# A change to a kernel

A Trainium2 kernel in raw Bass. Each change is traced through the code before it is run; then its result is given, and at the end why.

## The inputs

The reference program's inputs, by name, type and shape:

~~~text
L0_attn_x: float32 [8, 256, 128]
L0_attn_wave_w: float32 [16, 128]
L0_attn_wave_b: float32 [16]
L0_attn_kernel_w: float32 [512, 128]
L0_attn_kernel_b: float32 [512]
L0_attn_out_w: float32 [128, 128]
L0_ffn_ln_g: float32 [128]
L0_ffn_ln_b: float32 [128]
L0_ffn_abel_w: float32 [128, 128]
L0_ffn_abel_b: float32 [128]
L0_ffn_gate_w_moe: float32 [128, 8]
L0_ffn_gate_b_moe: float32 [8]
L0_ffn_w1: float32 [8, 128, 512]
L0_ffn_b1: float32 [8, 512]
L0_ffn_w2: float32 [8, 512, 128]
L0_ffn_b2: float32 [8, 128]
L0_ffn_gens: float32 [3, 128, 128]
L0_ffn_mix_w: float32 [256, 1]
L0_ffn_mix_b: float32 [1]
L1_attn_qkv_w: float32 [384, 128]
L1_attn_qkv_b: float32 [384]
L1_attn_proj_w: float32 [128, 128]
L1_attn_proj_b: float32 [128]
L1_ffn_Wg: float32 [128, 8]
L1_ffn_W1: float32 [8, 128, 256]
L1_ffn_W2: float32 [8, 128, 256]
L1_ffn_W3: float32 [8, 256, 128]
~~~

## The kernel

This version passes the check below. Parts that the changes do not touch are left out, as marked.

~~~python
from contextlib import ExitStack
import concourse.bass as bass
from concourse import mybir
F32 = mybir.dt.float32
F32R = mybir.dt.float32r
U32 = mybir.dt.uint32
ALU = mybir.AluOpType
ACT = mybir.ActivationFunctionType
AX = mybir.AxisListType.X
P = 128
B, L, C = 8, 256, 128
TOK = B * L
NT = TOK // P
# ... lines 14 to 16 left out
GB = 4
# ... lines 18 to 20 left out
E = 8
DF = 512
HID = 256
NH, HD = 16, 8
# ... lines 25 to 31 left out
def V(nc, own, eng):
    sem, state = own
    def link(ins):
        state[0] += 1
        ins.then_inc(sem, 1)
        eng.wait_ge(sem, state[0])
    return link
def loop_link(sem, eng, it, per):
    state = [0]
    def link(ins):
        state[0] += 1
        ins.then_inc(sem, 1)
        eng.wait_ge(sem, it * per + state[0])
    link.state = state
    return link
def bc(ap, axis, n):
    d = [list(x) for x in ap.ap]
    d.insert(axis, [0, n])
    return bass.AP(ap.tensor, ap.offset, d)
def build(nc, x_tok, x_T, x_conv, kw, kbias, outwT, head_rows, cst, edges, ident_d, ln_gb, abel_w, abel_b, gate_w, gate_b,
          w1, b1, w2, b2, gens, mix_w, mix_b, wqkv, bqkv, wv, bv, proj_w, proj_b, wg, w31, w32, w33, kd, out):
    top = ExitStack()
    def alloc(ctx):
        def sb(name, shape, dt=F32):
            return ctx.enter_context(nc.sbuf_tensor(name, shape, dt))
        def ps(name, shape):
            return ctx.enter_context(nc.psum_tensor(name, shape, F32))
        def sem(name):
            s = ctx.enter_context(nc.semaphore(name))
            if "dve" not in name:
                started.append(s)
            return s
        return sb, ps, sem
    started = []
    def start_at_one(eng):
        for s in started:
            eng.sem_inc(s, 1)
        started.clear()
    with top:
        sb, _, _ = alloc(top)
        ident = sb("ident", [P, P])
        ones_row = sb("ones_row", [1, P])
        eps_t = sb("eps_t", [P, 1])
        sT = sb("sT", [P, TOK])
        rot = sb("rot", [P, P])
        par_ctx = ExitStack()
        psb, _, _ = alloc(par_ctx)
# ... lines 79 to 87 left out
        gsb, _, _ = alloc(gens_ctx)
# ... lines 89 to 106 left out
            def _(sp):
                start_at_one(sp)
                for dst, src in ((kw_s, kw), (kb_s, kbias), (ident, ident_d), (cst_s, cst), (edges_s, edges)):
                    sp.dma_start(dst[:], src).then_inc(loaded, 16)
                with sp.Fori(0, NT // 2) as r:
                    for u in range(2):
                        sp.wait_ge(mm[u], 1 + r)
                        sp.dma_start(xs[u][:], x_conv[bass.ds(r * 2 + u, 1), :, :].rearrange("o c p -> (o c) p"))\
                            .then_inc(x_in[u], 16)
                for m in range(6):
                    sp.dma_start(gs[:, m, :], gens[m]).then_inc(g_in, 16)
                sp.wait_ge(g_in, 1 + 96)
                sp.wait_ge(loaded, 1 + 80)
            @block.tensor
            def _(pe):
                pe.wait_ge(loaded, 1 + 80)
                with pe.Fori(0, NT // 2) as r:
                    for u in range(2):
                        pe.wait_ge(x_in[u], 1 + r * 16 + 16)
                        pe.wait_ge(k_out[u], 1 + r)
                        nc.tensor.matmul(kps[u][:, 0:NK], xs[u][:], kw_s[:, 0:NK], start=True, stop=True)
                        nc.tensor.matmul(wps[u][:, 0:16], xs[u][:], kw_s[:, NK:NK + 16], start=True, stop=True)\
                            .then_inc(mm[u], 1)
            @block.scalar
            def _(act):
                with act.Fori(0, NT // 2) as r:
                    for u in range(2):
                        act.wait_ge(k_out[u], 1 + r + 1)
                        act.dma_start(kd[bass.ds(r * 2 + u, 1), :, :].rearrange("o p n -> (o p) n"), kst[u][:])\
                            .then_inc(k_dma[u], 16)
                act.wait_ge(wave_done, 1 + 1)
                nc.scalar.activation(par[:, FR], wave[:, :, 0:H0], ACT.Sigmoid).then_inc(act_done, 1)
                nc.scalar.activation(par[:, TMP], wave[:, :, H0:], ACT.Tanh).then_inc(act_done, 1)
                for u in range(2):
                    act.wait_ge(k_dma[u], 1 + 8 * 16)
            @block.gpsimd
            def _(pool):
                nc.gpsimd.memset(eps_t[:], EPS)
                nc.gpsimd.memset(ones_row[:], 1.0)
# ... lines 146 to 302 left out
        with ExitStack() as ctx:
# ... lines 304 to 333 left out
            o_ready, o_used, A_ready = sem("o_ready"), sem("o_used"), sem("A_ready")
# ... lines 335 to 337 left out
            def in_turn(eng, tile):
                tile(0, 0, 0, None)
                with eng.Fori(0, R8 - 1) as k:
                    tile(2 * k + 1, k, 1, (2 * k, k, 0))
                    tile(2 * k + 2, k + 1, 0, (2 * k + 1, k, 1))
                tile(NT - 1, R8 - 1, 1, (NT - 2, R8 - 1, 0))
# ... lines 344 to 413 left out
            def _(act):
# ... lines 415 to 429 left out
                def output(n, r, g):
                    act.wait_ge(o_ready, 1 + n + 1)
                    dst = sT[:, g * GB * L:(g + 1) * GB * L].rearrange("p (b a e) -> p b a e", b=GB, e=R8)
                    nc.scalar.copy(dst[:, :, :, bass.ds(r, 1)].rearrange("p b a e -> p b (a e)"),
                                   ops[:, 0:P].rearrange("p (b a) -> p b a", b=GB)).then_inc(o_used, 1)
                def tile(n, r, g, before):
                    act.wait_ge(g_ready, 1 + 2 * n + 1)
                    for h in range(H0):
                        if h == H0 // 2:
                            act.wait_ge(g_ready, 1 + 2 * n + 2)
                        last = nc.scalar.activation(
                            tts[g][:, :, h, :], cls[g][:, :, h, :], ACT.Abs,
                            scale=par[:, F2, bass.ds(n, 1), h:h + 1].rearrange("p a b -> p (a b)"))
# ... lines 443 to 457 left out
            def _(pe):
                pe.wait_ge(owh_set, 1 + 1)
                pe.wait_ge(ld, 1 + 64)
                with pe.Fori(0, R8) as r:
                    for g in range(2):
# ... lines 463 to 485 left out
                        last.then_inc(o_ready, 1)
            @block.vector
            def _(v):
# ... lines 489 to 493 left out
                def tile(n, r, g, before):
# ... lines 495 to 498 left out
                    for half in range(2):
                        heads = slice(half * H0 // 2, (half + 1) * H0 // 2)
# ... lines 501 to 537 left out
                in_turn(v, tile)
                v.wait_ge(o_used, 1 + NT)
                nc.vector.tensor_tensor(sT[:], XT[:], sT[:], ALU.subtract)
        par_ctx.close()
# ... lines 542 to 550 stand in the diff
            ins = nc.vector.bn_stats(stats[:, t, :], src[:, t, :])
        link(ins)
        one = lambda k: stats[:, 0:count, k:k + 1]
        link(nc.vector.tensor_tensor(mv[:, 0:count, 0:1], one(1), one(4), ALU.add))
        link(nc.vector.tensor_tensor(one(0), one(1), one(4), ALU.subtract))
        link(nc.vector.tensor_tensor(one(2), one(2), one(5), ALU.add))
        link(nc.vector.scalar_tensor_tensor(one(0), one(0), C / 4.0, one(0), ALU.mult, ALU.mult))
        link(nc.vector.tensor_scalar(mv[:, 0:count, 0:1], mv[:, 0:count, 0:1], 0.5, None, ALU.mult))
# ... lines 559 to 561 left out
        for t in range(count):
            ins = nc.vector.tensor_scalar(dst[:, t, :], src[:, t, :], mv[:, t, 0:1], std[:, t:t + 1],
                                          ALU.subtract, ALU.mult)
            if done is not None and (t + 1) % (count // parts) == 0:
                ins.then_inc(done, 1)
        if done is None:
            link(ins)
    def route_link(link, v, lg_ps, lg, m8, i8, i8f, dd, wd, it8, exp_go, exp_done, bias=None):
# ... lines 570 to 573 left out
        for t in range(NT):
            ins = nc.vector.max(m8[:, t, :], lg[:, t, :])
        link(ins)
        for t in range(NT):
            ins = nc.vector.max_index(i8[:, t, :], m8[:, t, :], lg[:, t, :])
        link(ins)
        link(nc.vector.tensor_copy(i8f[:], i8[:, :, 0:2]))
        nc.vector.tensor_tensor(dd[:, :, 0:1], m8[:, :, 1:2], m8[:, :, 0:1], ALU.subtract).then_inc(exp_go, 1)
# ... lines 582 to 585 left out
        for t in range(NT):
            nc.vector.tensor_scalar(wd[:, t, :], it8[:], i8f[:, t, 0:1], dd[:, t, 1:2], ALU.is_equal, ALU.mult)
            last = nc.vector.tensor_scalar(lg[:, t, :], it8[:], i8f[:, t, 1:2], dd[:, t, 0:1],
                                           ALU.is_equal, ALU.mult)
        link(last)
        link(nc.vector.tensor_tensor(wd[:], wd[:], lg[:], ALU.add))
    flat2 = lambda ap: ap.rearrange("p a b -> p (a b)")
    sb, _, _ = alloc(top)
    wqk = sb("wqk", [P, 2, 4, P])
    bqk = sb("bqk", [P, 2, 4])
# ... lines 596 to 602 stand in the diff
        sb, ps, sem = alloc(ctx)
        w1s = sb("w1s", [P, E, DF])
        w2s = sb("w2s", [P, E, 4, C])
# ... lines 606 to 652 left out
        block = ctx.enter_context(nc.Block())
        @block.sync
        def _(sp):
            start_at_one(sp)
            for dst, src in ((w1s[:], w1.rearrange("e d f -> d e f")),
                             (w2s[:], w2.rearrange("e (k f) d -> f e k d", f=P)),
                             (b1s[:], b1), (b2s[:], b2), (aw[:], abel_w), (abr[:], abel_b), (gw[:], gate_w),
                             (gbr[:], gate_b), (gb[:], ln_gb), (mixs[:].rearrange("p a c -> p (a c)"), mix_w),
                             (mb[:], mix_b)):
                sp.dma_start(dst, src).then_inc(wl, 16)
# ... lines 663 to 669 stand in the diff
        @block.gpsimd
        def _(pool):
            nc.gpsimd.iota(it8[:], pattern=[[1, E]], base=0, channel_multiplier=0,
                           allow_small_or_imprecise_dtypes=True).then_inc(wl_iota, 1)
            pool.wait_ge(wl, 1 + 176)
            pool.wait_ge(w_high, 1 + 1)
            nc.gpsimd.tensor_tensor(flat2(w1l[:]), flat2(w1s[:]), flat2(w1h[:]).bitcast(F32), ALU.subtract)\
                .then_inc(w_low, 1)
            for b in range(NT // TC):
                part = slice(b * CH, (b + 1) * CH)
                pool.wait_ge(x_high, 1 + b + 1)
                nc.gpsimd.tensor_tensor(xnl[:, part], xnT[:, part], xnh[:, part].bitcast(F32), ALU.subtract)\
                    .then_inc(x_low, 1)
        bank = lambda t: wide[:, t // TC, (t % TC) * P:(t % TC + 1) * P]
        chunks = wide[:].rearrange("p b (t c) -> p (b t) c", t=TC)
        @block.tensor
        def _(pe):
# ... lines 687 to 757 left out
        def _(act):
# ... lines 759 to 766 left out
            for b in range(NT // TC):
                act.wait_ge(xn_ready, 1 + b + 1)
                nc.scalar.copy(xnh[:, b * CH:(b + 1) * CH], xnT[:, b * CH:(b + 1) * CH]).then_inc(x_high, 1)
            act.wait_ge(exp_go, 1 + 1)
            nc.scalar.activation(dd[:, :, 0:1], dd[:, :, 0:1], ACT.Exp).then_inc(exp_done, 1)
            for b in range(NT // TC):
                act.wait_ge(ab_ready, 1 + b + 1)
                nc.scalar.activation(flat2(abel[:, b * TC:(b + 1) * TC, :]), wide[:, b, :], ACT.Gelu).then_inc(ab_act, 1)
# ... lines 775 to 784 left out
            for b in range(NT // TC):
                nc.scalar.copy(wT[:, b * CH:(b + 1) * CH], wide[0:E, b, :]).then_inc(wT_ready, 1)
            for b in range(NT // TC):
                act.wait_ge(tp_m, 1 + b + 1)
                nc.scalar.copy(moeT[:, b * CH:(b + 1) * CH], wide[:, b, :]).then_inc(moeT_ready, 1)
            act.wait_ge(z_go, 1 + 1)
            nc.scalar.activation(z[:, :, 0:1], z[:, :, 0:1], ACT.Exp, scale=-1.0).then_inc(z_done, 1)
            root(2)
            for b in range(NT // TC):
                act.wait_ge(tp_y, 1 + b + 1)
                nc.scalar.copy(xT_all[:, b * CH:(b + 1) * CH], wide[:, b, :]).then_inc(x2T_done, 1)
            act.wait_ge(x2T_done, 1 + NT // TC)
        @block.vector
        def _(v):
# ... lines 799 to 805 left out
            for b in range(NT // TC):
                v.wait_ge(tp_x, 1 + b + 1)
                nc.vector.tensor_scalar(xnT[:, b * CH:(b + 1) * CH], wide[:, b, :], gb[:, 0:1], gb[:, 1:2],
                                        ALU.mult, ALU.add).then_inc(xn_ready, 1)
# ... lines 810 to 814 left out
            with v.Fori(0, TOK // CH) as q:
                linked = loop_link(dve_loop, v, q, E * (TC - 1))
                for e in range(E):
                    v.wait_ge(e_ready, 1 + q * E + e + 1)
                    for t in range(TC):
# ... lines 820 to 823 left out
                        if e == 0:
                            ins = nc.vector.tensor_scalar(acc, part, weight, None, ALU.mult)
                        else:
                            ins = nc.vector.scalar_tensor_tensor(acc, part, weight, acc, ALU.mult, ALU.add)
                        if t < TC - 1:
                            linked(ins)
                        else:
                            ins.then_inc(e_used, 1)
# ... lines 832 to 849 left out
            for t in range(NT):
                ins = nc.vector.scalar_tensor_tensor(xh[:, t, :], nona[:, t, :], z[:, t, 1:2], x1[:, t, :],
                                                     ALU.mult, ALU.add)
            link(ins)
            norm_link(link, v, xh, xs_all, mv, stats, std, sqrt_go, sqrt_done, 2, NT, x2_ready)
    sb, _, _ = alloc(top)
    wgs = sb("wgs", [P, E])
    wa = sb("wa", [P, E, HID])
    wb = sb("wb", [P, E, HID])
    wc = sb("wc", [P, E, 2, C])
# ... lines 860 to 1103 stand in the diff
        xc = sb("xc", [P, TOK])
        xch, xcl = sb("xch", [P, TOK], F32R), sb("xcl", [P, TOK], F32R)
        lg = sb("lg6", [P, NT, E])
        m8 = sb("m86", [P, NT, 8])
# ... lines 1108 to 1125 left out
        S = {k: sem(k) for k in names}
        block = ctx.enter_context(nc.Block())
        @block.sync
        def _(sp):
            start_at_one(sp)
            for b in range(NT // TC):
                sp.wait_ge(S["y_ready6"], 1 + b + 1)
                sp.dma_start(out[b * CH:(b + 1) * CH, :].rearrange("(t p) c -> p t c", p=P),
                             y[:, b * TC:(b + 1) * TC, :]).then_inc(S["stored"], 16)
            sp.wait_ge(S["stored"], 1 + 16 * (NT // TC))
        @block.gpsimd
        def _(pool):
            nc.gpsimd.iota(it8[:], pattern=[[1, E]], base=0, channel_multiplier=0,
                           allow_small_or_imprecise_dtypes=True).then_inc(S["it8_set"], 1)
            for b in range(NT // TC):
                part = slice(b * CH, (b + 1) * CH)
                pool.wait_ge(S["x_high6"], 1 + b + 1)
                nc.gpsimd.tensor_tensor(xcl[:, part], xc[:, part], xch[:, part].bitcast(F32), ALU.subtract)\
                    .then_inc(S["x_low6"], 1)
        @block.tensor
        def _(pe):
# ... lines 1147 to 1158 left out
            with pe.Fori(0, TOK // CH) as q:
                def up(e):
                    for k in range(2):
                        pe.wait_ge(S["hid_done"], 1 + q * 16 + 2 * e + k - 1) if e + k >= 1 else \
                            pe.wait_ge(S["hid_done"], 1 + q * 16)
                        for dst, high, low, ready in ((h_ps[k], wah, wal, S["h_ready6"]),
# ... lines 1165 to 1168 left out
                            last.then_inc(ready, 1)
# ... lines 1170 to 1183 left out
        def _(act):
# ... lines 1185 to 1190 left out
            for b in range(NT // TC):
                act.wait_ge(S["staged6"], 1 + b + 1)
                nc.scalar.copy(xch[:, b * CH:(b + 1) * CH], xc[:, b * CH:(b + 1) * CH]).then_inc(S["x_high6"], 1)
# ... lines 1194 to 1204 left out
        def _(v):
# ... lines 1206 to 1215 left out
            with v.Fori(0, TOK // CH) as q:
# ... lines 1217 to 1226 left out
                def combine(e):
                    v.wait_ge(S["e_ready6"], 1 + q * E + e + 1)
                    for t in range(TC):
                        tile = bass.ds(q * TC + t, 1)
                        acc = moe[:, tile, :].rearrange("p a c -> p (a c)")
                        ins = nc.vector.scalar_tensor_tensor(acc, eo[e % 2][:, t * C:(t + 1) * C],
# ... lines 1233 to 1236 left out
                        else:
                            ins.then_inc(S["e_used6"], 1)
# ... lines 1239 to 1245 left out
def kernel(**inputs):
# ... lines 1247 to 1252 left out
    ar = {}
# ... lines 1254 to 1287 left out
    wqk = np.zeros((C, 2, 4, 4, 32), f32)
    bqk = np.zeros((4, 32, 2, 4), f32)
    for k in range(3):
        wqk[..., k * HD:(k + 1) * HD] = wq
        bqk[:, k * HD:(k + 1) * HD] = bq
    bqk[:, 3 * HD:3 * HD + 2, 1, :] = 1.0
    lo = np.zeros((4, 32, 2), f32)
    lo[:, HD:2 * HD, 0] = lo[:, 3 * HD + 1, 0] = lo[:, 2 * HD:3 * HD, 1] = 1.0
# ... lines 1296 to 1302 stand in the diff
    args, arrays = {}, {}
    for name, arr in ar.items():
        arrays[f"in_{name}"] = np.ascontiguousarray(arr)
        args[name] = nc.dram_tensor(f"in_{name}", arr.shape, F32, kind="ExternalInput").ap()
# ... lines 1307 to 1311 left out
~~~

## The check

Each version is built for the chip and then run in the instruction-level simulator with its race detector on. The run must end, and the outputs must be finite and agree with the reference within bounds. A version can fail by a data race, a semaphore race, a deadlock, NaN or inf, wrong values, a read of memory that it has not written, or a refusal by the build. The simulator fills memory that was never written with NaN and refuses most reads of bytes that still belong to an earlier tile. The race detector takes semaphore waits and drains, with what follows from them, as order. Queue order serves between TensorE's matmuls and transposes, except in the row-tile case below; on another engine it does not order a compute instruction's write after an earlier compute instruction's read, whatever the distance. It also counts as data races, when nothing orders them, two engines on one PSUM bank and 32-partition quadrant, reads included; two matmuls from different row tiles of one tiling mode into one bank and quadrant; and two Pool instructions in which different Q7 cores both read or both write the same 16 partitions, the cores being counted from each operand's start partition. A wait on an engine's compute instruction covers its earlier compute instructions. Most reads of SBUF or PSUM bytes last written under another tensor's name are refused, padding included.

## Change 1, to the kernel above

~~~diff
--- before.py
+++ after.py
@@ -542,9 +542,9 @@
         sb, _, _ = alloc(top)
         xs_all = sb("xs_all", [P, NT, P])
         xT_all = sb("xT_all", [P, TOK])
-        return finish(nc, top, alloc, start_at_one, ident, ones_row, eps_t, sT, rot, xs_all, xT_all, ln_gb, abel_w, abel_b, gate_w, gate_b,
+        return finish(nc, top, alloc, start_at_one, started, ident, ones_row, eps_t, sT, rot, xs_all, xT_all, ln_gb, abel_w, abel_b, gate_w, gate_b,
                       w1, b1, w2, b2, mix_w, mix_b, wqkv, bqkv, wv, bv, proj_w, proj_b, wg, w31, w32, w33, out)
-def finish(nc, top, alloc, start_at_one, ident, ones_row, eps_t, sT, rot, xs_all, xT_all, ln_gb, abel_w, abel_b, gate_w, gate_b,
+def finish(nc, top, alloc, start_at_one, started, ident, ones_row, eps_t, sT, rot, xs_all, xT_all, ln_gb, abel_w, abel_b, gate_w, gate_b,
            w1, b1, w2, b2, mix_w, mix_b, wqkv, bqkv, wv, bv, proj_w, proj_b, wg, w31, w32, w33, out):
     def norm_link(link, v, src, dst, mv, stats, std, sqrt_go, sqrt_done, n, count, done=None, parts=1):
         for t in range(count):
@@ -596,7 +596,7 @@
     lo_bias = sb("lo_bias", [P, 2, 4])
     lo_row = sb("lo_row", [P, 2])
     wvs = sb("wvs", [P, C])
-    bvr = sb("bvr", [1, C])
+    bvc = sb("bvc", [P, 1])
     pw = sb("pw", [P, C])
     pbr = sb("pbr", [1, C])
     with ExitStack() as ctx:
@@ -663,7 +663,7 @@
             for dst, src in ((wqk[:].rearrange("p a b c -> p (a b c)"), wqkv),
                              (bqk[:].rearrange("p a b -> p (a b)"), bqkv[:, 0:8]),
                              (lo_bias[:].rearrange("p a b -> p (a b)"), bqkv[:, 8:16]), (lo_row[:], bqkv[:, 16:18]),
-                             (wvs[:], wv), (bvr[:], bv), (pw[:], proj_w), (pbr[:], proj_b)):
+                             (wvs[:], wv), (bvc[:], bv), (pw[:], proj_w), (pbr[:], proj_b)):
                 sp.dma_start(dst, src).then_inc(weights_in, 16)
             sp.wait_ge(weights_in, 1 + 128)
             sp.wait_ge(wl, 1 + 176)
@@ -860,244 +860,370 @@
     wah, wal, wbh, wbl = (sb(k, [P, E, HID], F32R) for k in ("wah", "wal", "wbh", "wbl"))
     with ExitStack() as ctx:
         sb, ps, sem = alloc(ctx)
-        xb = sb("xb", [P, L])
         hi = [sb(f"hi{u}", [P, 2, L], F32R) for u in range(2)]
-        qf = [sb(f"qf{u}", [P, 4, L], F32R) for u in range(2)]
-        kf = [sb(f"kf{u}", [P, 4, L], F32R) for u in range(2)]
-        va = [sb(f"va{u}", [P, 2, NH, 32]) for u in range(2)]
+        qf = [sb(f"qf{u}", [P, 4, L], F32R) for u in range(3)]
+        kf = [sb(f"kf{u}", [P, 4, L], F32R) for u in range(3)]
+        va = [sb(f"va{u}", [P, 2, NH, 32]) for u in range(3)]
         mx = sb("mx", [P, 2, NH])
         mxx = sb("mxx", [P, 2, 4, 4, 32])
-        pt = [sb(f"pt{u}", [P, 2, L]) for u in range(4)]
-        os_ = sb("os_", [P, 2, 512])
+        pt = [sb(f"pt{u}", [P, 2, L]) for u in range(8)]
+        os_ = [sb(f"os{u}", [P, 2, 512]) for u in range(2)]
         o = sb("o", [P, 2, C])
         den = sb("den", [P, 2, NH])
         oT = sb("oT", [P, L])
-        qk_ps = [ps(f"qk_ps{u}", [P, 512]) for u in range(2)]
+        bv_all = sb("bv_all", [P, P])
+        add_row = sb("add_row", [P, C])
+        x_ps = [ps(f"x_ps{u}", [P, 512]) for u in range(2)]
         s_ps = [ps(f"s_ps{u}", [P, 512]) for u in range(2)]
         st_ps = [ps(f"st_ps{u}", [P, 512]) for u in range(2)]
         o_ps = [ps(f"o_ps{u}", [P, 512]) for u in range(2)]
-        v_ps, tail_ps = s_ps
-        staged, ffn1_in, ffn1_high = sem("staged5"), sem("ffn1_in"), sem("ffn1_high")
+        ffn1_in, ffn1_high = sem("ffn1_in"), sem("ffn1_high")
         proj_ready, hi_ready, proj_used = sem("proj_ready"), sem("hi_ready"), sem("proj_used")
-        v_ready, v_used, s_ready, s_used, max_ready = (sem(k) for k in ("v_ready", "v_used", "s_ready", "s_used",
-                                                                         "max_ready"))
-        st_ready, p_ready, pv_ready = sem("st_ready"), sem("p_ready"), sem("pv_ready")
-        o_ready, ot_ready, oT_done, pj_ready, pj_used = (sem(k) for k in ("o_ready5", "ot_ready", "oT_done",
-                                                                          "pj_ready", "pj_used"))
-        os_ready, ob_ready = sem("os_ready"), sem("ob_ready")
-        dve, pool_set = sem("dve5"), sem("pool_set")
-        begun5 = sem("begun5")
+        v_ready, v_used, s_ready, s_used = (sem(k) for k in ("v_ready", "v_used", "s_ready", "s_used"))
+        max_set, max_ready, max_added = (sem(k) for k in ("max_set", "max_ready", "max_added"))
+        st_ready, p_ready, pv_ready, os_ready = (sem(k) for k in ("st_ready", "p_ready", "pv_ready", "os_ready"))
+        ob_ready, o_ready, ot_ready, oT_done, pj_ready, pj_used = (
+            sem(k) for k in ("ob_ready", "o_ready5", "ot_ready", "oT_done", "pj_ready", "pj_used"))
+        bv_set, row_ready, row_used, row_added = (sem(k) for k in ("bv_set", "row_ready", "row_used", "row_added"))
+        dve, va_set = sem("dve5"), sem("va_set")
         block = ctx.enter_context(nc.Block())
+        started.clear()
         SCALE = float(HD) ** -0.5
-        PJ = 6
-        def in_turn(eng, batch):
-            batch(0, 0, None)
-            with eng.Fori(0, B // 2 - 1) as k:
-                batch(2 * k + 1, 1, 2 * k)
-                batch(2 * k + 2, 0, 2 * k + 1)
-            batch(B - 1, 1, B - 2)
-            batch(None, 0, B - 1)
+        STEPS = NH // 2
+        ROUNDS = B + 2
+        whole = range(B)
+        def later(s):
+            return s ^ 1
         @block.sync
         def _(sp):
-            start_at_one(sp)
             for dst, src in ((wgs[:], wg), (wa[:], w31.rearrange("e d f -> d e f")),
                              (wb[:], w32.rearrange("e d f -> d e f")),
                              (wc[:], w33.rearrange("e (k f) d -> f e k d", f=P))):
                 sp.dma_start(dst, src).then_inc(ffn1_in, 16)
-            sp.wait_ge(ffn1_in, 1 + 64)
+            sp.wait_ge(ffn1_in, 64)
         @block.gpsimd
         def _(pool):
-            nc.gpsimd.memset(mxx[:].rearrange("p t g s c -> p (t g s c)"), 0.0)
-            for u in range(2):
-                nc.gpsimd.memset(va[u][:].rearrange("p t h d -> p (t h d)"), 0.0).then_inc(pool_set, 1)
-            pool.wait_ge(pool_set, 1 + 2)
-            for u in range(2):
-                nc.gpsimd.memset(va[u][:, :, :, HD:HD + 1], 1.0).then_inc(pool_set, 1)
-            with pool.Fori(0, B) as b:
-                pool.wait_ge(proj_ready, 1 + PJ * b)
-                nc.gpsimd.tensor_copy(xb[:], xT_all[:, bass.ds(b * L, L)]).then_inc(staged, 1)
-            pool.wait_ge(ffn1_in, 1 + 64)
-            for high, whole in ((wah, wa), (wbh, wb)):
-                last = nc.gpsimd.tensor_copy(flat2(high[:]), flat2(whole[:]))
+            nc.gpsimd.memset(bv_all[:], 1.0).then_inc(bv_set, 1)
+            pool.wait_ge(bv_set, 1)
+            nc.gpsimd.tensor_scalar(bv_all[:], bv_all[:], bvc[:], None, ALU.mult).then_inc(bv_set, 1)
+            for u in range(3):
+                nc.gpsimd.memset(va[u][:].rearrange("p t h d -> p (t h d)"), 0.0).then_inc(va_set, 1)
+            nc.gpsimd.memset(mxx[:].rearrange("p t g s c -> p (t g s c)"), 0.0).then_inc(va_set, 1)
+            pool.wait_ge(va_set, 4)
+            for u in range(3):
+                nc.gpsimd.memset(va[u][:, :, :, HD:HD + 1], 1.0).then_inc(va_set, 1)
+            pool.wait_ge(row_used, 1)
+            nc.gpsimd.tensor_tensor(xs_all[:], xs_all[:], bc(add_row[:], 1, NT), ALU.add).then_inc(row_added, 1)
+            pool.wait_ge(ffn1_in, 64)
+            for high, full in ((wah, wa), (wbh, wb)):
+                last = nc.gpsimd.tensor_copy(flat2(high[:]), flat2(full[:]))
             last.then_inc(ffn1_high, 1)
-            pool.wait_ge(ffn1_high, 1 + 1)
-            for low, high, whole in ((wal, wah, wa), (wbl, wbh, wb)):
-                nc.gpsimd.tensor_tensor(flat2(low[:]), flat2(whole[:]), flat2(high[:]).bitcast(F32), ALU.subtract)
+            pool.wait_ge(ffn1_high, 1)
+            for low, high, full in ((wal, wah, wa), (wbl, wbh, wb)):
+                nc.gpsimd.tensor_tensor(flat2(low[:]), flat2(full[:]), flat2(high[:]).bitcast(F32), ALU.subtract)
         @block.tensor
         def _(pe):
-            pe.wait_ge(begun5, 1)
-            def project(b, i, which, pair, waits=True):
-                pe.wait_ge(proj_used, PJ * b + i) if waits else None
+            def project(b, which, pair, x):
+                for j in range(2):
+                    last = nc.tensor.matmul(x_ps[x][:, j * L:(j + 1) * L], wqk[:, which, 2 * pair + j, :],
+                                            xT_all[:, b * L:(b + 1) * L], start=True, stop=True)
+                last.then_inc(proj_ready, 1)
+            def value_rows(b, x):
+                for t in range(2):
+                    last = nc.tensor.matmul(x_ps[x][:, t * C:(t + 1) * C], xT_all[:, b * L + t * P:b * L + (t + 1) * P],
+                                            wvs[:], start=True, stop=True)
+                last.then_inc(v_ready, 1)
+            def scores(i, s):
+                sb_, tb = i, i - 1
+                if sb_ in whole:
+                    if s % 4 == 0:
+                        pe.wait_ge(proj_used, 4 * sb_ + 4)
+                    n = 16 * sb_ + 2 * s
+                    if n >= 2:
+                        pe.wait_ge(s_used, n)
+                if tb in whole:
+                    if s % 4 == 0:
+                        pe.wait_ge(max_added, 2 * tb + s // 4 + 1)
+                    m = 16 * tb + 2 * s
+                    if m >= 2:
+                        pe.wait_ge(p_ready, m)
+                for t in range(2):
+                    if sb_ in whole:
+                        for k in range(2):
+                            h = 2 * s + k
+                            rows = slice(32 * (h % 4), 32 * (h % 4) + 32)
+                            last = nc.tensor.matmul(s_ps[k][:, t * L:(t + 1) * L],
+                                                    qf[sb_ % 3][rows, h // 4, t * P:(t + 1) * P],
+                                                    kf[sb_ % 3][rows, h // 4, :], start=True, stop=True,
+                                                    tile_position=(32 * (h % 4), 0))
+                            if t == 1:
+                                last.then_inc(s_ready, 1)
+                    if tb in whole:
+                        for k in range(2):
+                            h = 2 * later(s) + k
+                            rows = slice(32 * (h % 4), 32 * (h % 4) + 32)
+                            last = nc.tensor.matmul(st_ps[k][:, t * L:(t + 1) * L],
+                                                    kf[tb % 3][rows, h // 4, t * P:(t + 1) * P],
+                                                    qf[tb % 3][rows, h // 4, :], start=True, stop=True,
+                                                    tile_position=(32 * (h % 4), 0))
+                            if t == 1:
+                                last.then_inc(st_ready, 1)
+            def values(b, g):
+                if b not in whole:
+                    return
+                pe.wait_ge(p_ready, 16 * b + 4 * g + 4)
+                if g == 0:
+                    pe.wait_ge(v_used, b + 1)
+                if g % 2 == 0 and b > 0:
+                    pe.wait_ge(os_ready, 2 * (b - 1) + g // 2 + 1)
+                for tk in range(2):
+                    for r in range(4):
+                        h = 4 * g + r
+                        last = nc.tensor.matmul(o_ps[g // 2][32 * r:32 * r + 32, (g % 2) * L:(g % 2 + 1) * L],
+                                                va[b % 3][:, tk, h, :], pt[h % 8][:, tk, :],
+                                                start=(tk == 0), stop=(tk == 1), tile_position=(0, 32 * r))
+                last.then_inc(pv_ready, 1)
+            def maxima(b, half, x):
+                pe.wait_ge(max_set, 2 * b + half + 1)
+                for j in range(2):
+                    for t in range(2):
+                        last = nc.tensor.transpose(x_ps[x][:, j * L + t * P:j * L + (t + 1) * P],
+                                                   mxx[:, t, 2 * half + j].rearrange("p s c -> p (s c)"), ident[:])
+                last.then_inc(max_ready, 1)
+            def by_token(b, t, x):
+                pe.wait_ge(os_ready, 2 * b + 2)
+                for g in range(4):
+                    last = nc.tensor.transpose(x_ps[x][:, g * P:(g + 1) * P],
+                                               os_[b % 2][:, g // 2, (g % 2) * L + t * P:(g % 2) * L + (t + 1) * P],
+                                               ident[:])
+                last.then_inc(ob_ready, 1)
+            pe.wait_ge(bv_set, 2)
+            nc.tensor.matmul(x_ps[0][:, 0:C], bv_all[:], pw[:], start=True, stop=False)
+            nc.tensor.matmul(x_ps[0][:, 0:C], ones_row[:], pbr[:], start=False, stop=True).then_inc(row_ready, 1)
+            project(0, 1, 0, 1)
+            pe.wait_ge(row_used, 1)
+            project(0, 1, 1, 0)
+            pe.wait_ge(proj_used, 1)
+            project(0, 0, 0, 1)
+            pe.wait_ge(proj_used, 2)
+            project(0, 0, 1, 0)
+            pe.wait_ge(proj_used, 3)
+            value_rows(0, 1)
+            for i in range(ROUNDS):
+                scores(i, 0)
+                values(i - 2, 3)
+                if i - 1 in whole:
+                    pe.wait_ge(proj_used, 4 * i)
+                    if i >= 2:
+                        pe.wait_ge(pj_used, i - 2)
+                    maxima(i - 1, 1, 0)
+                scores(i, 1)
+                if i + 1 in whole:
+                    pe.wait_ge(proj_used, 4 * i + 4)
+                    pe.wait_ge(v_used, i + 1)
+                    project(i + 1, 1, 0, 1)
+                scores(i, 2)
+                values(i - 1, 0)
+                if i + 1 in whole:
+                    if i >= 1:
+                        pe.wait_ge(max_added, 2 * i)
+                    else:
+                        pe.wait_ge(proj_used, 4)
+                    value_rows(i + 1, 0)
+                scores(i, 3)
+                if i - 2 in whole:
+                    if i + 1 in whole:
+                        pe.wait_ge(proj_used, 4 * i + 5)
+                        pe.wait_ge(v_used, i + 2)
+                    elif i - 1 in whole:
+                        pe.wait_ge(max_added, 2 * i)
+                    pe.wait_ge(proj_used, 4 * min(i + 1, B))
+                    by_token(i - 2, 0, 0)
+                    by_token(i - 2, 1, 1)
+                scores(i, 4)
+                values(i - 1, 1)
+                if i in whole:
+                    if i - 2 in whole:
+                        pe.wait_ge(o_ready, 2 * (i - 2) + 2)
+                    if i + 1 in whole:
+                        pe.wait_ge(proj_used, 4 * i + 5)
+                    maxima(i, 0, 1)
+                if i + 1 in whole:
+                    if i - 2 in whole:
+                        pe.wait_ge(o_ready, 2 * (i - 2) + 2)
+                    pe.wait_ge(v_used, i + 2)
+                    project(i + 1, 1, 1, 0)
+                scores(i, 5)
+                if i + 1 in whole:
+                    pe.wait_ge(max_added, 2 * i + 1)
+                    project(i + 1, 0, 0, 1)
+                if i - 2 in whole:
+                    pe.wait_ge(o_ready, 2 * (i - 2) + 2)
+                    if i + 1 in whole:
+                        pe.wait_ge(proj_used, 4 * i + 6)
+                    for t in range(2):
+                        last = nc.tensor.transpose(x_ps[0][:, t * P:(t + 1) * P], o[:, t, :], ident[:])
+                    last.then_inc(ot_ready, 1)
+                scores(i, 6)
+                values(i - 1, 2)
+                if i + 1 in whole:
+                    pe.wait_ge(proj_used, 4 * i + 7)
+                    project(i + 1, 0, 1, 1)
+                if i - 2 in whole:
+                    pe.wait_ge(oT_done, i - 1)
+                    for t in range(2):
+                        last = nc.tensor.matmul(x_ps[0][:, t * C:(t + 1) * C], oT[:, t * P:(t + 1) * P], pw[:],
+                                                start=True, stop=True)
+                    last.then_inc(pj_ready, 1)
+                scores(i, 7)
+        @block.scalar
+        def _(act):
+            def high(n, which, pair):
+                act.wait_ge(proj_ready, n + 1)
+                if n >= 2:
+                    act.wait_ge(proj_used, n - 1)
                 for j in range(2):
                     g = 2 * pair + j
-                    last = nc.tensor.matmul(qk_ps[i % 2][:, j * L:(j + 1) * L], wqk[:, which, g, :], xb[:],
-                                            start=True, stop=(i < 4))
-                    if i >= 4:
-                        for t in range(2):
-                            last = nc.tensor.matmul(qk_ps[i % 2][:, j * L + t * P:j * L + (t + 1) * P],
-                                                    mxx[:, t, g, :, :].rearrange("p s c -> p (s c)"), ident[:],
-                                                    start=False, stop=(t == 1))
-                last.then_inc(proj_ready, 1)
-            def scores(b, u, h, out_ps, stat, mov, ready):
-                rows = slice(32 * (h % 4), 32 * (h % 4) + 32)
-                for t in range(2):
-                    last = nc.tensor.matmul(out_ps[h % 2][:, t * L:(t + 1) * L],
-                                            stat[u][rows, h // 4, t * P:(t + 1) * P], mov[u][rows, h // 4, :],
-                                            start=True, stop=True, tile_position=(32 * (h % 4), 0))
-                last.then_inc(ready, 1)
-            def values(b, u, h):
-                pe.wait_ge(p_ready, 1 + 16 * b + h + 1)
-                if h == 0:
-                    pe.wait_ge(os_ready, 1 + b)
-                slot = slice(32 * (h % 4), 32 * (h % 4) + 32)
-                g = h // 4
-                for tk in range(2):
-                    last = nc.tensor.matmul(o_ps[g // 2][slot, (g % 2) * L:(g % 2 + 1) * L], va[u][:, tk, h, :],
-                                            pt[h % 4][:, tk, :], start=(tk == 0), stop=(tk == 1),
-                                            tile_position=(0, 32 * (h % 4)))
-                last.then_inc(pv_ready, 1)
-            def batch(b, u, before):
-                if b is not None:
-                    pe.wait_ge(staged, 1 + b + 1)
-                    if before is not None:
-                        pe.wait_ge(o_ready, 1 + before)
-                    for i, (which, pair) in enumerate(((1, 0), (1, 1), (0, 0), (0, 1))):
-                        project(b, i, which, pair, before is not None or i >= 2)
-                    if before is not None:
-                        pe.wait_ge(s_used, 1 + 16 * b)
-                    for t in range(2):
-                        nc.tensor.matmul(v_ps[:, t * C:(t + 1) * C], xb[:, t * P:(t + 1) * P], wvs[:],
-                                         start=True, stop=False)
-                        last = nc.tensor.matmul(v_ps[:, t * C:(t + 1) * C], ones_row[:], bvr[:],
-                                                start=False, stop=True)
-                    last.then_inc(v_ready, 1)
-                if before is not None:
-                    pe.wait_ge(proj_used, 1 + PJ * before + PJ)
-                for h in range(NH + 2):
-                    if before is not None and h < NH:
-                        if h >= 2:
-                            pe.wait_ge(p_ready, 1 + 16 * before + h - 1)
-                        scores(before, 1 - u, h, st_ps, kf, qf, st_ready)
-                    if b is not None and h < NH:
-                        if h == 0:
-                            pe.wait_ge(proj_used, 1 + PJ * b + 4)
-                            pe.wait_ge(v_used, 1 + b + 1)
-                        if h == 1 and before is not None:
-                            pe.wait_ge(pj_used, 1 + before)
-                        if h >= 2:
-                            pe.wait_ge(s_used, 1 + 16 * b + h - 1)
-                        scores(b, u, h, s_ps, qf, kf, s_ready)
-                    if before is not None and h >= 2:
-                        values(before, 1 - u, h - 2)
-                if b is not None:
-                    pe.wait_ge(max_ready, 1 + b + 1)
-                    project(b, 4, 0, 0)
-                    project(b, 5, 0, 1)
-                if before is not None:
-                    pe.wait_ge(os_ready, 1 + before + 1)
-                    if b is not None:
-                        pe.wait_ge(proj_used, 1 + PJ * b + 6)
-                    for t in range(2):
-                        for g in range(4):
-                            last = nc.tensor.transpose(qk_ps[t][:, g * P:(g + 1) * P],
-                                                       os_[:, g // 2, (g % 2) * L + t * P:(g % 2) * L + (t + 1) * P],
-                                                       ident[:])
-                    last.then_inc(ob_ready, 1)
-                    pe.wait_ge(o_ready, 1 + before + 1)
-                    for t in range(2):
-                        last = nc.tensor.transpose(tail_ps[:, t * P:(t + 1) * P], o[:, t, :], ident[:])
-                    last.then_inc(ot_ready, 1)
-                    pe.wait_ge(oT_done, 1 + before + 1)
-                    for t in range(2):
-                        nc.tensor.matmul(tail_ps[:, L + t * C:L + (t + 1) * C], oT[:, t * P:(t + 1) * P], pw[:],
-                                         start=True, stop=False)
-                        last = nc.tensor.matmul(tail_ps[:, L + t * C:L + (t + 1) * C], ones_row[:], pbr[:],
-                                                start=False, stop=True)
-                    last.then_inc(pj_ready, 1)
-            in_turn(pe, batch)
-        @block.scalar
-        def _(act):
-            act.wait_ge(begun5, 1)
-            def high(b, i, which, pair):
-                act.wait_ge(proj_ready, 1 + PJ * b + i + 1)
+                    last = nc.scalar.activation(hi[n % 2][:, j, :], x_ps[(n + 1) % 2][:, j * L:(j + 1) * L] if n < 4
+                                                else x_ps[0 if n % 4 == 1 else 1][:, j * L:(j + 1) * L], ACT.Identity,
+                                                bias=lo_bias[:, which, g:g + 1], scale=lo_row[:, which:which + 1])
+                last.then_inc(hi_ready, 1)
+            def value_rows(b, x):
+                act.wait_ge(v_ready, b + 1)
+                nc.scalar.copy(va[b % 3][:, :, :, 0:HD], x_ps[x][:, 0:2 * C].rearrange("p (t h d) -> p t h d", t=2, h=NH))\
+                    .then_inc(v_used, 1)
+            def powers(b, s):
+                if b not in whole:
+                    return
+                for k in range(2):
+                    h = 2 * later(s) + k
+                    act.wait_ge(st_ready, 16 * b + 2 * s + k + 1)
+                    done = 4 * b + h // 4 - 1
+                    if done >= 1:
+                        act.wait_ge(pv_ready, done)
+                    nc.scalar.activation(pt[h % 8][:].rearrange("p t q -> p (t q)"), st_ps[k][:], ACT.Exp, scale=SCALE)\
+                        .then_inc(p_ready, 1)
+            def outputs(b, j):
+                if b not in whole:
+                    return
+                act.wait_ge(pv_ready, 4 * b + 2 * j + 2)
+                if b >= 2:
+                    act.wait_ge(ob_ready, 2 * (b - 2) + 2)
+                nc.scalar.copy(os_[b % 2][:, j, :], o_ps[j][:]).then_inc(os_ready, 1)
+            act.wait_ge(va_set, 7)
+            act.wait_ge(row_ready, 1)
+            nc.scalar.copy(add_row[:], x_ps[0][:, 0:C]).then_inc(row_used, 1)
+            high(0, 1, 0)
+            high(1, 1, 1)
+            high(2, 0, 0)
+            high(3, 0, 1)
+            value_rows(0, 1)
+            for i in range(ROUNDS):
+                powers(i - 1, 0)
+                powers(i - 1, 1)
+                outputs(i - 2, 1)
+                powers(i - 1, 2)
+                if i + 1 in whole:
+                    high(4 * i + 4, 1, 0)
+                    value_rows(i + 1, 0)
+                powers(i - 1, 3)
+                powers(i - 1, 4)
+                powers(i - 1, 5)
+                outputs(i - 1, 0)
+                if i + 1 in whole:
+                    high(4 * i + 5, 1, 1)
+                powers(i - 1, 6)
+                if i + 1 in whole:
+                    high(4 * i + 6, 0, 0)
+                if i - 2 in whole:
+                    act.wait_ge(ot_ready, i - 1)
+                    nc.scalar.copy(oT[:], x_ps[0][:, 0:L]).then_inc(oT_done, 1)
+                powers(i - 1, 7)
+                if i + 1 in whole:
+                    high(4 * i + 7, 0, 1)
+        @block.vector
+        def _(v):
+            link = V(nc, (dve, [0]), v)
+            def split(n, which, pair):
+                v.wait_ge(hi_ready, n + 1)
+                dst = (qf, kf)[which][(n // 4) % 3]
+                x = (n + 1) % 2 if n < 4 else (0 if n % 4 == 1 else 1)
                 for j in range(2):
                     g = 2 * pair + j
-                    last = nc.scalar.activation(hi[i % 2][:, j, :], qk_ps[i % 2][:, j * L:(j + 1) * L], ACT.Identity,
-                                                bias=lo_bias[:, which, g:g + 1], scale=lo_row[:, which:which + 1])
-                last.then_inc(hi_ready, 1)
-            def batch(b, u, before):
-                if b is not None:
-                    for i, (which, pair) in enumerate(((1, 0), (1, 1), (0, 0), (0, 1))):
-                        high(b, i, which, pair)
-                if before is not None:
-                    for h in range(NH):
-                        act.wait_ge(st_ready, 1 + 16 * before + h + 1)
-                        if h >= 4:
-                            act.wait_ge(pv_ready, 1 + 16 * before + h - 3)
-                        nc.scalar.activation(pt[h % 4][:].rearrange("p t q -> p (t q)"), st_ps[h % 2][:],
-                                             ACT.Exp, scale=SCALE).then_inc(p_ready, 1)
-                    act.wait_ge(pv_ready, 1 + 16 * before + 16)
-                    for j in range(2):
-                        last = nc.scalar.copy(os_[:, j, :], o_ps[j][:])
-                    last.then_inc(os_ready, 1)
-                if b is not None:
-                    high(b, 4, 0, 0)
-                    high(b, 5, 0, 1)
-            in_turn(act, batch)
-        @block.vector
-        def _(v):
-            v.wait_ge(begun5, 1)
-            v.wait_ge(pool_set, 1 + 4)
-            def split(b, i, u, which, pair):
-                v.wait_ge(hi_ready, 1 + PJ * b + i + 1)
-                dst = (qf, kf)[which][u]
-                for j in range(2):
-                    g = 2 * pair + j
-                    last = nc.vector.scalar_tensor_tensor(dst[:, g, :], qk_ps[i % 2][:, j * L:(j + 1) * L],
-                                                          bqk[:, which, g:g + 1], hi[i % 2][:, j, :].bitcast(F32),
+                    last = nc.vector.scalar_tensor_tensor(dst[:, g, :], x_ps[x][:, j * L:(j + 1) * L],
+                                                          bqk[:, which, g:g + 1], hi[n % 2][:, j, :].bitcast(F32),
                                                           ALU.add, ALU.subtract)
                 last.then_inc(proj_used, 1)
-            def batch(b, u, before):
-                if b is not None:
-                    for i, (which, pair) in enumerate(((1, 0), (1, 1), (0, 0), (0, 1))):
-                        split(b, i, u, which, pair)
-                    v.wait_ge(v_ready, 1 + b + 1)
-                    nc.vector.tensor_copy(va[u][:, :, :, 0:HD],
-                                          v_ps[:, 0:2 * C].rearrange("p (t h d) -> p t h d", t=2, h=NH))\
-                        .then_inc(v_used, 1)
-                    for h in range(NH):
-                        v.wait_ge(s_ready, 1 + 16 * b + h + 1)
-                        nc.vector.tensor_reduce(mx[:, :, h:h + 1], s_ps[h % 2][:].rearrange("p (t k) -> p t k", t=2),
-                                                AX, ALU.max).then_inc(s_used, 1)
-                    v.wait_ge(s_used, 1 + 16 * b + 16)
-                    for t in range(2):
-                        for c in range(2):
-                            last = nc.vector.tensor_scalar(
-                                mxx[:, t, :, :, 3 * HD + c:3 * HD + c + 1].rearrange("p g s c -> p (g s) c"),
-                                bc(mx[:, t, :], 2, 1), -1.0, None, ALU.mult)
-                    last.then_inc(max_ready, 1)
-                if b is not None:
-                    split(b, 4, u, 0, 0)
-                    split(b, 5, u, 0, 1)
-                if before is not None:
-                    v.wait_ge(ob_ready, 1 + before + 1)
-                    link = loop_link(dve, v, before, 1)
-                    heads = [qk_ps[t][:].rearrange("p (h d) -> p h d", h=NH) for t in range(2)]
-                    for t in range(2):
-                        ins = nc.vector.reciprocal(den[:, t, :],
-                                                   heads[t][:, :, HD:HD + 1].rearrange("p h d -> p (h d)"))
-                    link(ins)
-                    for t in range(2):
-                        last = nc.vector.tensor_tensor(o[:, t, :].rearrange("p (h d) -> p h d", h=NH),
-                                                       heads[t][:, :, 0:HD], bc(den[:, t, :], 2, HD), ALU.mult)
-                    last.then_inc(o_ready, 1)
-                    v.wait_ge(ot_ready, 1 + before + 1)
-                    nc.vector.tensor_copy(oT[:], tail_ps[:, 0:L]).then_inc(oT_done, 1)
-                    v.wait_ge(pj_ready, 1 + before + 1)
-                    x2 = xs_all[:, bass.ds(before * 2, 2), :]
-                    nc.vector.tensor_tensor(x2, tail_ps[:, L:L + 2 * C].rearrange("p (t c) -> p t c", t=2), x2, ALU.add)\
+            def largest(b, s):
+                if b not in whole:
+                    return
+                for k in range(2):
+                    h = 2 * s + k
+                    v.wait_ge(s_ready, 16 * b + h + 1)
+                    nc.vector.tensor_reduce(mx[:, :, h:h + 1], s_ps[k][:].rearrange("p (t k) -> p t k", t=2),
+                                            AX, ALU.max).then_inc(s_used, 1)
+            def negated(b, half):
+                if b not in whole:
+                    return
+                v.wait_ge(s_used, 16 * b + 8 * half + 8)
+                m = mx[:, :, 8 * half:8 * half + 8]
+                cols = mxx[:, :, 2 * half:2 * half + 2].rearrange("p t g s c -> p t (g s) c")
+                top_, rest = (cols[:, :, :, 3 * HD + c:3 * HD + c + 1].rearrange("p t h c -> p t (h c)") for c in range(2))
+                link(nc.vector.tensor_scalar(top_.bitcast(F32R), m, -1.0, None, ALU.mult))
+                nc.vector.scalar_tensor_tensor(rest, m, -1.0, top_, ALU.mult, ALU.subtract).then_inc(max_set, 1)
+            def add_maxima(b, half, x):
+                if b not in whole:
+                    return
+                v.wait_ge(max_ready, 2 * b + half + 1)
+                q = qf[b % 3][:, 2 * half:2 * half + 2, :].rearrange("p g q -> p (g q)")
+                nc.vector.tensor_tensor(q, x_ps[x][:], q.bitcast(F32), ALU.add).then_inc(max_added, 1)
+            def averaged(b):
+                if b not in whole:
+                    return
+                heads = [x_ps[t][:].rearrange("p (h d) -> p h d", h=NH) for t in range(2)]
+                if b >= 1:
+                    v.wait_ge(ot_ready, b)
+                for t in range(2):
+                    v.wait_ge(ob_ready, 2 * b + t + 1)
+                    ins = nc.vector.reciprocal(den[:, t, :], heads[t][:, :, HD:HD + 1].rearrange("p h d -> p (h d)"))
+                link(ins)
+                for t in range(2):
+                    nc.vector.tensor_tensor(o[:, t, :].rearrange("p (h d) -> p h d", h=NH), heads[t][:, :, 0:HD],
+                                            bc(den[:, t, :], 2, HD), ALU.mult).then_inc(o_ready, 1)
+            v.wait_ge(va_set, 4)
+            split(0, 1, 0)
+            split(1, 1, 1)
+            split(2, 0, 0)
+            split(3, 0, 1)
+            for i in range(ROUNDS):
+                largest(i, 0)
+                largest(i, 1)
+                add_maxima(i - 1, 1, 0)
+                largest(i, 2)
+                if i + 1 in whole:
+                    split(4 * i + 4, 1, 0)
+                largest(i, 3)
+                negated(i, 0)
+                averaged(i - 2)
+                largest(i, 4)
+                largest(i, 5)
+                add_maxima(i, 0, 1)
+                if i + 1 in whole:
+                    split(4 * i + 5, 1, 1)
+                largest(i, 6)
+                if i + 1 in whole:
+                    split(4 * i + 6, 0, 0)
+                largest(i, 7)
+                if i + 1 in whole:
+                    split(4 * i + 7, 0, 1)
+                if i - 2 in whole:
+                    v.wait_ge(row_added, 1)
+                    v.wait_ge(pj_ready, i - 1)
+                    x2 = xs_all[:, 2 * (i - 2):2 * (i - 2) + 2, :]
+                    nc.vector.tensor_tensor(x2, x_ps[0][:, 0:2 * C].rearrange("p (t c) -> p t c", t=2), x2, ALU.add)\
                         .then_inc(pj_used, 1)
-            in_turn(v, batch)
+                negated(i, 1)
+            v.wait_ge(row_added, 1)
     with ExitStack() as ctx:
         sb, ps, sem = alloc(ctx)
         it8 = sb("it86", [P, E])
@@ -1296,7 +1422,7 @@
     lo_bias = np.where(lo[..., None] > 0, bqk, f32(0))
     ar["wqkv"] = wqk.reshape(C, 2 * 4 * P)
     ar["bqkv"] = np.concatenate([bqk.reshape(P, 8), lo_bias.reshape(P, 8), lo.reshape(P, 2)], axis=1)
-    ar["wv"], ar["bv"] = a["L1_attn_qkv_w"][2 * C:].T, a["L1_attn_qkv_b"][2 * C:].reshape(1, C)
+    ar["wv"], ar["bv"] = a["L1_attn_qkv_w"][2 * C:].T, a["L1_attn_qkv_b"][2 * C:].reshape(C, 1)
     ar["proj_w"], ar["proj_b"] = a["L1_attn_proj_w"].T, a["L1_attn_proj_b"].reshape(1, C)
     ar["wg"], ar["w31"], ar["w32"], ar["w33"] = (a[f"L1_ffn_{k}"] for k in ("Wg", "W1", "W2", "W3"))
     nc = bacc.Bacc("TRN2", target_bir_lowering=False, num_devices=1)
~~~

### Trace

1. The hunks, in order.
 - `finish` gains the argument `started`.
 - `bvr [1, C]` becomes `bvc [P, 1]`. Its DMA line and the host reshape to `(C, 1)` follow.
 - Attention buffers: `qf`, `kf`, `va` go to three slots, `pt` to eight, `os_` to two. `xb` goes. `bv_all` and `add_row` are new.
 - PSUM: `x_ps`, `s_ps`, `st_ps`, `o_ps`, two banks each, eight in all. `qk_ps` and the aliases `v_ps`, `tail_ps` go.
 - Semaphores: `staged`, `begun5`, `pool_set` go. `max_set`, `max_added`, `bv_set`, `row_*`, `va_set` come. `start_at_one(sp)` is gone from this block, so all of them start at 0, and `started.clear()` takes them off the list that the last context's `start_at_one` raises.
 - All five engine programs are rewritten as an unrolled loop over `ROUNDS` = 10.

2. Do the semaphore bases agree? `started.clear()` empties the list after this context's `sem` calls, and `start_at_one(sp)` is gone from this block. The waits lost their `1 +`. The list is cleared in place, so the last context's `sem` calls fill the same list again and its own `start_at_one` serves it. One wait reads 0, `pe.wait_ge(pj_used, i - 2)` at i = 2; it is met at once. Bases agree.

3. Is the bias folding right? `bv_all[p, m] = bv[p]`, so the first matmul gives sum over p of bv[p]·pw[p, c] in every row. `ones_row` and `pbr` add the projection bias. Softmax weights sum to 1, so adding this row to every token of `xs_all` is equivalent. ACT writes `add_row` and raises `row_used`; Pool waits on it, adds, raises `row_added`; DVE waits `row_added` before touching `xs_all`. `bvc` is filled in the earlier block under `weights_in` 1 + 128. Pool's `memset` and `tensor_scalar` on `bv_all` are separated by `bv_set` 1. Sound.

4. Is the maximum put in correctly? `top_` is -m rounded to F32R, `rest` is -m - `top_`, in columns 24 and 25 of each 32-block. The transposes bring them to rows 24 and 25, and `add_maxima` adds them to `qf`, zero there. `kf` holds 1.0 in those rows. `mxx` zeros come from the fourth `va_set`, which DVE awaits. Values agree.

5. Row tiles in the score banks: `s_ps[0]` takes head 0 at row tile 0, then head 2 at row tile 64. Queue order does not serve across row tiles. At s = 1, `pe.wait_ge(s_used, 16 * sb_ + 2)` waits for both reductions, each behind `s_ready`. For `st_ps`, `p_ready` m plays the same part: step s runs heads 2(s^1) and 2(s^1)+1, and after s steps ACT has made 2s increments. Closed.

6. `pt[h % 8]`: head h overwrites head h-8, whose group is h//4 - 2, so 4b + h//4 - 1 increments of `pv_ready` are needed. That is `done`. Group g needs `p_ready` 16b+4g+4, and pairs swap inside a group of four, so the count is exact. `os_[b % 2]` is guarded by `ob_ready` 2(b-2)+2. `o_ps[j]` reuse is guarded by `os_ready` 2(b-1)+g//2+1. Closed.

7. Now `x_ps`, which many users share. In a middle round, i = 4, bank 0 goes to: `maxima(3, 1, 0)`, `value_rows(5, 0)`, `by_token(2, 0, 0)`, `project(5, 1, 1, 0)`, the `o` transposes, the projection of batch 2. Guards in that order: `pj_used` 2 (batch 1's add), `max_added` 8, `v_used` 6, `o_ready` 6, `proj_used` 22, `oT_done` 3. Each covers the previous reader.
 Bank 1: `project(5, 1, 0, 1)` behind `proj_used` 20; `by_token(2, 1, 1)` behind `proj_used` 21; `maxima(4, 0, 1)` behind `o_ready` 6; `project(5, 0, 0, 1)` behind `max_added` 9; `project(5, 0, 1, 1)` behind `proj_used` 23. Closed.

8. First rounds. i = 0: `value_rows(1, 0)` waits `proj_used` 4, and bank 0's earlier user is n = 3. i = 1: `maxima(0, 1, 0)` follows `scores(1, 0)`, which waited `proj_used` 8. Closed.

9. Last rounds: does every reuse of bank 0 keep its guard? The only wait on `pj_used` in PE's program stands inside `if i - 1 in whole:`.
 At i = 8, i-1 = 7 is in range: `pj_used` 6 covers batch 5's add. Round 8 then runs `by_token(6, ...)` and, later, batch 6's projection into `x_ps[0][:, 0:256]`, raising `pj_ready` to 7.
 At i = 9, i-1 = 8 is out of range, so `maxima` and its wait are skipped. `scores(9, s)` has neither part, so it emits nothing. `values(7, 3)` waits `p_ready` 128. Then comes `by_token(7, 0, 0)`: i+1 is out, the `elif i - 1 in whole` is out, leaving `pe.wait_ge(proj_used, 32)` and, inside, `os_ready` 16. It then writes all four column blocks of `x_ps[0]`.

10. Can another chain order batch 6's add before that write? The add is DVE's `nc.vector.tensor_tensor(x2, x_ps[0][:, 0:2 * C]...)` in round 8, after `pj_ready` 7. Its only increment is `pj_used` 7, which nobody awaits. `proj_used` 32 was reached in round 6. `max_added` 16 and `o_ready` 14 come before the add in DVE's order. `p_ready` 128 comes from ACT's `powers(7, 7)`, which needs `st_ready` and `pv_ready`, both PE's. `os_ready` 16 comes from `outputs(7, 1)`, which needs `pv_ready` 32 and `ob_ready` 12, PE's again. DVE's next increments after the add, `averaged(7)`'s, come after `by_token` itself. So nothing orders DVE's read of bank 0 against PE's transposes into it. The Trainium skill's PSUM page says a TensorE write and a VectorE read of one bank and quadrant are not arbitrated, and need a semaphore.

11. Could a deadlock come first? In round i, DVE's `averaged(i-2)` waits on `by_token`, which needs only `scores(i, 3)` and ACT's `outputs(i-2, 1)`, both earlier. PE's `proj_used` 4i+7 needs `split(4i+6)` after `largest(i, 6)`, whose scores PE has issued. No cycle appears. The new buffers come to some 72 KiB beside roughly 90 KiB of long-lived ones, and eight banks fit.

12. Weighing: the rest of the rotation is guarded, and the single hole is round 9, where the `pj_used` wait went with the skipped maxima. The missing order is there on every schedule, although the values may well come out right in practice. The forecast is a data race on `x_ps[0]` between the last batch's transposes and batch 6's residual add.

Verdict before the run: it fails with a data race (chance of passing: 8 in 100).

### Result

The version failed with a data race.

~~~text
PsumBankConflict: PSUM bank conflict (core 0): PE WRITE(x_ps0) and the earlier DVE READ(x_ps0) both use PSUM bank 0, partitions 0-31, and nothing orders them: the earlier instruction is DVE instruction #1054 and engine PE is only synchronized with DVE instructions through #1053.
Prior Instruction I-5569 : DVE TensorTensor wait:S[pj_ready]>=7 out=[dt.float32@xs_all_set+1536:[[2048, 128], [1, 256]]] in=[dt.float32@x_ps0_set:[[512, 128], [1, 256]], dt.float32@xs_all_set+1536:[[2048, 128], [1, 256]]] op=AluOpType.add  update:S[pj_used]++1
Current Instruction I-4445 :  PE Matmult wait:S[os_ready]>=16 out=[dt.float32@x_ps0_set:[[512, 128], [1, 128]]] in=[dt.float32@ident_set:[[128, 128], [1, 128]], dt.float32@os1_set:[[1024, 128], [1, 128]]] start_tensor_calc=True stop_tensor_calc=True is_transpose=True tile_size=(128, 128) tile_position=(0, 0) 
~~~

## Trying a fix

Steps 9 and 10 found this. The message's DVE #1054, waiting `pj_ready` 7, is batch 6's add; the PE write waiting `os_ready` 16 is `by_token(7, 0, 0)`. Round 9 needs `pj_used` 7 there; the other bank reuses hold their guards.

~~~diff
--- before.py
+++ after.py
@@ -1038,4 +1038,6 @@
                     elif i - 1 in whole:
                         pe.wait_ge(max_added, 2 * i)
+                    else:
+                        pe.wait_ge(pj_used, i - 2)
                     pe.wait_ge(proj_used, 4 * min(i + 1, B))
                     by_token(i - 2, 0, 0)
~~~

The `else` runs only at i = 9 and waits for `pj_used` 7, the increment of batch 6's add, before PE rewrites `x_ps[0]`. That add needs `pj_ready` 7, already issued in round 8, and `row_added`, so no cycle arises. Bank 1's last reader is covered by `o_ready` 14. The remaining risk is wrong values or a fault in the last context that the stop hid; both look small. Chance of passing: 87 in 100.

The patched version passed the check.

The run confirms that waiting for `pj_used` 7 before `by_token(7, 0, 0)` closes the fault, and that no deadlock or further fault shows in the check; the patched version was not run on a chip. The patch cures the fault. It gives up only the unordered overlap of batch 6's add with those transposes, and keeps all of the change.

## Why change 1 failed

The deciding rule, from the check and the message, is that two engines on one PSUM bank and quadrant need an order. The Trainium skill's PSUM page states it of the chip too: TensorE writes are not held back for a VectorE read, and where the two collide the chip raises an error and the read mostly gets wrong data. A chip is therefore exposed.

Before the change, the by-token transposes went to `qk_ps`, while the add read `tail_ps`. After batch 6's add, the next writer of that bank was the `o` transposes of batch 7, which waited for a later `o_ready`. After the earlier adds it was the scores of head 1, which waited for `pj_used`.

The trace in hindsight. Steps 9 and 10 decided it, and they hold: they name the skipped wait and close every other chain.

Step 1 is false where it says that all five engine programs become a loop over `ROUNDS`: only the tensor, scalar and vector programs do, while the sync and gpsimd programs run their work once outside any such loop. Nothing in the verdict rests on it.

Step 11 is false where it says `by_token` "needs only `scores(i, 3)` and ACT's `outputs(i-2, 1)`": the code also has it wait for `proj_used` 4i+5 and `v_used` i+2 while i+1 is in range, `max_added` 2i at i = 7 and i = 8, and `proj_used` 4·min(i+1, 8). All of these are met earlier, so no cycle follows.

Step 12's "values may well come out right in practice" is a guess without support.

The patched version, which adds one wait, settles that the check meets no deadlock, that space suffices, and that the check finds no other hole.

To carry over. When an unrolled pipeline shares PSUM banks between stages, trace the drain rounds separately: where a stage is skipped, list the waits inside its condition and check whether a later writer of the same bank relied on them and has no other wait that gives the order.
